# A change to a kernel

A Trainium2 kernel in Tile for eight cores. Each change is traced through the code before it is run; then its result is given, and at the end why.

## The inputs

From the reference program:

~~~python
kernel_name = 'mk_adj_preln_d2_adj_r2_09d77f'
~~~

The reference program's inputs, by name, type and shape, before any split over the cores:

~~~text
x: bfloat16 [32, 256, 128]
adj: bfloat16 [256, 256]
L0_gnn_W: bfloat16 [128, 128]
L0_gnn_a: bfloat16 [256, 1]
L1_gnn_Wg0: bfloat16 [128, 128]
L1_gnn_bg0: bfloat16 [128]
L1_gnn_Wg1: bfloat16 [128, 128]
L1_gnn_bg1: bfloat16 [128]
L1_gnn_Wih: bfloat16 [4, 512, 128]
L1_gnn_Whh: bfloat16 [4, 512, 128]
L1_gnn_bih: bfloat16 [4, 512]
L1_gnn_bhh: bfloat16 [4, 512]
~~~

## The kernel

This version passes the check below.

~~~python
from concourse import bass, mybir
from concourse.libnrt import PhysicalAddress
from concourse.replica_groups import get_dma_mask_from_physical, logical_to_physical_core_id
from concourse.masks import make_identity
BF = mybir.dt.bfloat16
F32 = mybir.dt.float32
ALU = mybir.AluOpType
ACT = mybir.ActivationFunctionType
AX = mybir.AxisListType
EPS = 1e-5
NB = 4
WIN = {1: 256, 2: 128, 3: 86, 4: 64}
def input_shard_spec():
    return {"x": (("core_a", "core_b", "hbm"), None, None)}
def kernel(tc, ins, outs):
    nc = tc.nc
    out = outs[0]
    x = ins["x"]
    P = nc.tensor
    V = nc.vector
    S = nc.scalar
    G = nc.gpsimd
    with (
        tc.sbuf_pool(name="const", bufs=1) as cp,
        tc.sbuf_pool(name="act", bufs=4) as ap,
        tc.sbuf_pool(name="lstm", bufs=2) as lp,
        tc.tile_pool(name="psf", bufs=4, space=bass.MemoryType.PSUM) as pf,
        tc.tile_pool(name="psl", bufs=4, space=bass.MemoryType.PSUM) as pl,
    ):
        def c_tile(shape, dt, name):
            return cp.tile(shape, dt, name=name, tag=name)
        xs = [c_tile([128, 2, 128], BF, f"x{b}") for b in range(NB)]
        w_sb = c_tile([128, 128], BF, "w_sb")
        a_sb = c_tile([128, 2], BF, "a_sb")
        adj = c_tile([128, 2, 256], BF, "adj")
        wg = c_tile([128, 2, 128], BF, "wg")
        bgc = c_tile([128, 2, 128], BF, "bgc")
        wih = c_tile([128, 4, 4, 128], BF, "wih")
        whh = c_tile([128, 4, 4, 128], BF, "whh")
        bt = c_tile([128, 4, 128], BF, "bt")
        G.memset(bt[:], 0.0)
        ident = c_tile([128, 128], BF, "ident")
        make_identity(nc, ident[:])
        for b in range(NB):
            nc.sync.dma_start(out=xs[b][:], in_=x[b, :, :].rearrange("(p s) f -> p s f", s=2))
        S.dma_start(out=w_sb[:], in_=ins["L0_gnn_W"][:, :])
        S.dma_start(out=a_sb[:], in_=ins["L0_gnn_a"][:, :].rearrange("(k o) u -> o (k u)", k=2))
        S.dma_start(out=adj[:], in_=ins["adj"][:, :].rearrange("(p s) m -> p s m", s=2))
        for k, nm in enumerate(["L1_gnn_Wg0", "L1_gnn_Wg1"]):
            nc.sync.dma_start(out=wg[:, k, :], in_=ins[nm][:, :])
        for k, nm in enumerate(["L1_gnn_bg0", "L1_gnn_bg1"]):
            nc.sync.dma_start(out=bgc[:, k, :], in_=ins[nm][:].partition_broadcast(128))
        S.dma_start(out=wih[:], in_=ins["L1_gnn_Wih"][:, :, :].rearrange("w (q k) f -> q w k f", k=4))
        nc.sync.dma_start(out=whh[:], in_=ins["L1_gnn_Whh"][:, :, :].rearrange("w (q k) f -> q w k f", k=4))
        nc.sync.dma_start(out=bt[0:4, :, :], in_=ins["L1_gnn_bih"][:, :].rearrange("w (g r) -> g w r", g=4))
        nc.sync.dma_start(out=bt[4:8, :, :], in_=ins["L1_gnn_bhh"][:, :].rearrange("w (g r) -> g w r", g=4))
        mhalf = c_tile([128, 2], F32, "mhalf")
        G.memset(mhalf[:], -0.5)
        sel = c_tile([128, 4], BF, "sel")
        G.tensor_tensor(sel[:], ident[:, 0:4], ident[:, 4:8], ALU.add)
        E = c_tile([128, 4, 256], BF, "E")
        for slot, gate in enumerate((0, 1, 3, 2)):
            G.tensor_copy(E[:, slot, :], sel[:, gate:gate + 1].to_broadcast([128, 256]))
        maskb = c_tile([128, 2, 2, 128], BF, "maskb")
        V.tensor_scalar(
            maskb[:], adj[:].rearrange("p s (q t) -> p s t q", t=2), 0.0, -1e30, ALU.is_equal, ALU.mult
        )
        wt_ps = pf.tile([128, 128], BF, name="wt_ps", tag="f")
        P.transpose(wt_ps[:], w_sb[:], ident[:])
        wt = c_tile([128, 128], BF, "wt")
        V.tensor_copy(wt[:], wt_ps[:])
        a12_ps = pf.tile([128, 384], F32, name="a12_ps", tag="f")
        P.matmul(a12_ps[:, 0:256], wt[:], a_sb[:, 0:1].to_broadcast([128, 256]), start=True, stop=True)
        P.matmul(a12_ps[:, 256:384], wt[:], a_sb[:, 1:2].to_broadcast([128, 128]), start=True, stop=True)
        a12 = c_tile([128, 384], BF, "a12")
        V.tensor_copy(a12[:], a12_ps[:])
        A1 = a12[:, 0:256]
        A2 = a12[:, 256:384]
        adjT = c_tile([128, 2, 256], BF, "adjT")
        adjT_ps = pf.tile([128, 2, 2, 128], BF, name="adjT_ps", tag="f")
        for s2 in range(2):
            for s in range(2):
                P.transpose(adjT_ps[:, s2, s, :], adj[:, s, s2::2], ident[:])
        V.tensor_copy(adjT[:].rearrange("j k (p s) -> j k s p", s=2), adjT_ps[:])
        rb = c_tile([128, 2, 256], BF, "rb")
        rb_ps = pf.tile([128, 2, 256], F32, name="rb_ps", tag="f")
        for k in range(2):
            for s2 in range(2):
                P.matmul(rb_ps[:, k, :], bgc[:, k, :], adjT[:, s2, :], start=(s2 == 0), stop=(s2 == 1))
        V.tensor_copy(rb[:], rb_ps[:])
        wT = {}
        for nm, w, first in (("ih", wih, 0), ("hh", whh, 1)):
            t = c_tile([128, 4, 4, 128], BF, f"wT_{nm}")
            wT[nm] = t
            for w0 in range(0, 4, 2):
                ws = [q for q in (w0, w0 + 1) if q >= first]
                ps = pf.tile([128, 2, 4, 128], BF, name="wt4_ps", tag="f")
                for q in ws:
                    for k in range(4):
                        P.transpose(ps[:, q - w0, k, :], w[:, q, k, :], ident[:])
                for q in ws:
                    S.copy(
                        t[:, q, :, :].rearrange("f g (r k) -> f k g r", k=4),
                        ps[:, q - w0, :, :].rearrange("f k (g r) -> f k g r", g=4),
                    )
        def layernorm(src, dst, relu):
            st = ap.tile([128, 6], F32, name="st", tag="st")
            V.bn_stats(st[:], src.rearrange("p s f -> p f s"))
            rstd = ap.tile([128, 2], F32, name="rstd", tag="rstd")
            st3 = st[:].rearrange("p (s k) -> p s k", s=2)
            var = ap.tile([128, 2], F32, name="var", tag="var")
            G.tensor_scalar(var[:], st3[:, :, 2], 1.0 / 128, EPS, ALU.mult, ALU.add)
            G.tensor_tensor(rstd[:], var[:], mhalf[:], ALU.pow)
            for s in range(2):
                V.tensor_scalar(
                    dst[:, s, :], src[:, s, :], st3[:, s, 1:2], rstd[:, s:s + 1], ALU.subtract, ALU.mult
                )
            if relu:
                V.tensor_scalar(dst, dst, 0.0, None, ALU.max)
        ys, hTs, obs = [], [], []
        last_exp = None
        for b in range(NB):
            xt = xs[b][:]
            hn = ap.tile([128, 2, 128], BF, name="hn", tag="hn")
            layernorm(xt, hn[:], False)
            hT_ps = pf.tile([128, 2, 128], BF, name="hT_ps", tag="f")
            for s in range(2):
                P.transpose(hT_ps[:, s, :], hn[:, s, :], ident[:])
            hT = ap.tile([128, 2, 128], BF, name="hT", tag="hT")
            V.tensor_scalar(hT[:], hT_ps[:], 0.0, None, ALU.max)
            hTf = hT[:].rearrange("f s p -> f (s p)")
            wh_ps = pf.tile([128, 2, 128], F32, name="wh_ps", tag="f")
            for s in range(2):
                P.matmul(wh_ps[:, s, :], hT[:, s, :], w_sb[:], start=True, stop=True)
            wh = ap.tile([128, 2, 129], BF, name="wh", tag="wh")
            G.memset(wh[:, :, 128:129], 1.0)
            S.copy(wh[:, :, 0:128], wh_ps[:])
            z_ps = pf.tile([128, 2, 256], F32, name="z_ps", tag="f")
            for s in range(2):
                P.matmul(z_ps[:, s, :], ident[:], maskb[:, s, :, :].rearrange("p a b -> p (a b)"), start=True, stop=False)
                P.matmul(z_ps[:, s, :], hT[:, s, :], A1, start=False, stop=False)
                P.matmul(z_ps[:, s, :], A2, hTf, start=False, stop=True)
            zn = ap.tile([128, 2, 256], F32, name="zn", tag="zn")
            nmx = ap.tile([128, 2], F32, name="nmx", tag="nmx")
            for s in range(2):
                V.tensor_scalar(
                    zn[:, s, :], z_ps[:, s, :], -0.2, 3e38, ALU.mult, ALU.min, accum_out=nmx[:, s:s + 1]
                )
            nm = ap.tile([128, 2], F32, name="nm", tag="nm")
            V.scalar_tensor_tensor(nm[:], nmx[:], 5.0, nmx[:], ALU.mult, ALU.min)
            e = ap.tile([128, 2, 256], F32, name="e", tag="e")
            V.scalar_tensor_tensor(e[:], zn[:], -1.0, z_ps[:], ALU.mult, ALU.max)
            pr = ap.tile([128, 2, 256], BF, name="pr", tag="pr")
            for s in range(2):
                last_exp = S.activation(pr[:, s, :], e[:, s, :], ACT.Exp, bias=nm[:, s:s + 1])
            pT_ps = pf.tile([128, 2, 2, 128], BF, name="pT_ps", tag="f")
            for s2 in range(2):
                for s in range(2):
                    P.transpose(pT_ps[:, s2, s, :], pr[:, s, s2 * 128:(s2 + 1) * 128], ident[:])
            pT = ap.tile([128, 2, 2, 128], BF, name="pT", tag="pT")
            V.tensor_copy(pT[:], pT_ps[:])
            at_ps = pf.tile([128, 2, 129], F32, name="at_ps", tag="f")
            for s in range(2):
                for s2 in range(2):
                    P.matmul(at_ps[:, s, :], pT[:, s2, s, :], wh[:, s2, :], start=(s2 == 0), stop=(s2 == 1))
            rinv = ap.tile([128, 2], F32, name="rinv", tag="rinv")
            V.reciprocal(rinv[:], at_ps[:, :, 128])
            y = c_tile([128, 2, 128], BF, f"y{b}")
            ys.append(y)
            for s in range(2):
                V.scalar_tensor_tensor(
                    y[:, s, :], at_ps[:, s, 0:128], rinv[:, s:s + 1], xt[:, s, :], ALU.mult, ALU.add
                )
            h2 = ap.tile([128, 2, 128], BF, name="h2", tag="h2")
            layernorm(y[:], h2[:], True)
            t1_ps = pf.tile([128, 256], F32, name="t1_ps", tag="f")
            for s in range(2):
                P.matmul(t1_ps[:], h2[:, s, :], adjT[:, s, :], start=(s == 0), stop=(s == 1))
            t1 = ap.tile([128, 256], BF, name="t1", tag="t1")
            S.copy(t1[:], t1_ps[:])
            g1_ps = pf.tile([128, 256], F32, name="g1_ps", tag="f")
            P.matmul(g1_ps[:], wg[:, 0, :], t1[:], start=True, stop=False)
            P.matmul(g1_ps[:], ident[:], rb[:, 0, :], start=False, stop=True)
            g1 = ap.tile([128, 256], BF, name="g1", tag="g1")
            V.tensor_scalar(g1[:], g1_ps[:], 0.0, None, ALU.max)
            u2_ps = pf.tile([128, 2, 128], F32, name="u2_ps", tag="f")
            for s in range(2):
                P.matmul(u2_ps[:, s, :], g1[:, s::2], wg[:, 1, :], start=True, stop=True)
            u2 = ap.tile([128, 2, 128], BF, name="u2", tag="u2")
            S.copy(u2[:], u2_ps[:])
            g2_ps = pf.tile([128, 256], F32, name="g2_ps", tag="f")
            for s in range(2):
                P.matmul(g2_ps[:], u2[:, s, :], adjT[:, s, :], start=(s == 0), stop=False)
            P.matmul(g2_ps[:], ident[:], rb[:, 1, :], start=False, stop=True)
            hp = c_tile([128, 264], BF, f"hp{b}")
            hTs.append(hp)
            G.memset(hp[:, 256:264], 0.0)
            V.tensor_scalar(hp[:, 0:256], g2_ps[:], 0.0, None, ALU.max)
        def wsl(nm, w, gate):
            return wT[nm][:, w - 1, gate, :]
        GATE = (0, 1, 3, 2)
        def lstm_p1(b):
            hp = hTs[b]
            io_ps = pl.tile([128, 2, 256], F32, name="io_ps", tag="l")
            g_ps = pl.tile([128, 256], F32, name="g_ps", tag="l")
            for dst, slot in ((g_ps[:], 3), (io_ps[:, 0, :], 0), (io_ps[:, 1, :], 2)):
                P.matmul(dst, bt[:, 0, :], E[:, slot, :], start=True, stop=False)
                P.matmul(dst, wsl("ih", 1, GATE[slot]), hp[:, 0:256], start=False, stop=True)
            T = lp.tile([128, 4, 256], BF, name="T1", tag=f"T1_{b}")
            S.activation(T[:, 2, :], g_ps[:], ACT.Tanh)
            sig = S.activation(T[:, 0:2, :], io_ps[:], ACT.Sigmoid)
            V.tensor_tensor(T[:, 3, :], T[:, 0, :], T[:, 2, :], ALU.mult)
            th = lp.tile([128, 256], BF, name="th", tag=f"th_{b}")
            S.activation(th[:], T[:, 3, :], ACT.Tanh)
            V.tensor_tensor(hp[:, 0:256], T[:, 1, :], th[:], ALU.mult)
        state = {}
        def lstm_step(b, p, t):
            hp = hTs[b]
            N = WIN[p]
            nw = 256 // p
            first, last = t == 0, t == p - 1
            xin = hp[:, t:t + p * (N - 1) + 1:p]
            ps = pl.tile([128, 4, 128], F32, name="ls_ps", tag="l")
            ps = ps[:, :, :].rearrange("p a b -> p (a b)")[:, 0:4 * N].rearrange("p (a b) -> p a b", a=4)
            slots = (0, 2, 3) if first else (0, 1, 2, 3)
            nmm = len(slots) * (1 if first else 2)
            P.matmul(ps, bt[:, p - 1, :], E[:, :, 0:N], start=True, stop=False)
            k = 0
            parts = [("ih", xin)] + ([] if first else [("hh", state[b][0])])
            for nm, rhs in parts:
                for slot in slots:
                    k += 1
                    P.matmul(ps[:, slot, :], wsl(nm, p, GATE[slot]), rhs, start=False, stop=(k == nmm))
            T = lp.tile([128, 5, N], BF, name="T", tag=f"T{p}_{b}") if first else state[b][1]
            if first:
                S.activation(T[:, 0::2, :][:, 0:2, :], ps[:, 0::2, :], ACT.Sigmoid)
            else:
                S.activation(T[:, 0:3, :], ps[:, 0:3, :], ACT.Sigmoid)
            S.activation(T[:, 3, :], ps[:, 3, :], ACT.Tanh)
            Tn = lp.tile([128, 5, N], BF, name="T", tag=f"T{p}_{b}")
            c = Tn[:, 4, :]
            if first:
                V.tensor_tensor(c, T[:, 0, :], T[:, 3, :], ALU.mult)
            else:
                uv = lp.tile([128, 2, N], BF, name="uv", tag=f"uv{p}_{b}")
                V.tensor_tensor(uv[:], T[:, 0:2, :], T[:, 3:5, :], ALU.mult)
                V.tensor_tensor(c, uv[:, 0, :], uv[:, 1, :], ALU.add)
            th = lp.tile([128, N], BF, name="th", tag=f"th{p}_{b}")
            S.activation(th[:], c, ACT.Tanh)
            if last:
                V.tensor_tensor(hp[:, p - 1:p - 1 + p * (nw - 1) + 1:p], T[:, 2, 0:nw], th[:, 0:nw], ALU.mult)
            else:
                h = lp.tile([128, N], BF, name="h", tag=f"h{p}_{b}")
                V.tensor_tensor(h[:], T[:, 2, :], th[:], ALU.mult)
                state[b] = (h[:], Tn)
        for b in range(NB):
            lstm_p1(b)
        for p in (2, 3, 4):
            for t in range(p):
                for b in range(NB):
                    lstm_step(b, p, t)
        for b in range(NB):
            o_ps = pf.tile([128, 2, 128], BF, name="o_ps", tag="f")
            for s in range(2):
                P.transpose(o_ps[:, s, :], hTs[b][:, s:256:2], ident[:])
            ob = c_tile([128, 256], BF, f"ob{b}")
            obs.append(ob)
            V.tensor_tensor(ob[:].rearrange("p (s f) -> p s f", s=2), o_ps[:], ys[b][:], ALU.add)
        alls = [c_tile([128, 7, 256], BF, f"all{b}") for b in range(NB)]
        outv = out[:, :, :].rearrange("(r b) (p s) f -> b p r (s f)", b=NB, s=2)
        with tc.collective(
            replica_groups=[list(range(8))], shared_outs=[t[:] for t in alls], sems=NB
        ) as cc:
            for arm in tc.SwitchCoreId([mybir.EngineType.Pool, mybir.EngineType.SP], n=128):
                rank = arm.logical % 8
                if rank == 0:
                    cc.wait_entry_barrier(synchronizes=[])
                    for b in range(NB):
                        nc.sync.dma_start(out=outv[b, :, 0, :], in_=obs[b][:])
                    for b in range(NB):
                        tot = 0
                        for r in range(1, 8):
                            src = logical_to_physical_core_id(arm.logical + r)
                            m = get_dma_mask_from_physical(src, arm.pa.phys)
                            tot += bin(m).count("1")
                        cc.wait_inc(cc.sems[b], tot, acquire=[alls[b][:]])
                        nc.sync.dma_start(out=outv[b, :, 1:8, :], in_=alls[b][:])
                else:
                    dst = logical_to_physical_core_id(arm.logical - rank)
                    pa = PhysicalAddress.from_phys(dst)
                    m = get_dma_mask_from_physical(arm.pa.phys, dst)
                    for b in range(NB):
                        cc.remote_dma(
                            alls[b][:, rank - 1, :], obs[b][:], remote_sem=cc.sems[b],
                            pid=pa.pnc, routing_id=pa.rid, dma_engine_mask=m,
                        )
~~~

## The check

Each version is built for the chip and then run in the instruction-level simulator with its race detector on. The run must end, and the outputs must be finite and agree with the reference within bounds. A version can fail by a data race, a semaphore race, a deadlock, NaN or inf, wrong values, a read of memory that it has not written, or a refusal by the build. The simulator fills memory that was never written with NaN and refuses most reads of bytes that still belong to an earlier tile. Tile gives a tile its slot at its first write; tiles of one tag take their slots in the order in which the code first writes them, while other ready work may be reordered; a deadlock over slots is found when the kernel is built.

## Change 1, to the kernel above

~~~diff
--- before.py
+++ after.py
@@ -20,15 +20,16 @@
     V = nc.vector
     S = nc.scalar
     G = nc.gpsimd
+    NoSync = mybir.DependencyInfo(mybir.DependencyClass.NoSync, mybir.DependencyReason.DATA)
     with (
         tc.sbuf_pool(name="const", bufs=1) as cp,
-        tc.sbuf_pool(name="act", bufs=4) as ap,
         tc.sbuf_pool(name="lstm", bufs=2) as lp,
-        tc.tile_pool(name="psf", bufs=4, space=bass.MemoryType.PSUM) as pf,
-        tc.tile_pool(name="psl", bufs=4, space=bass.MemoryType.PSUM) as pl,
+        tc.tile_pool(name="ps", bufs=2, space=bass.MemoryType.PSUM) as pp,
     ):
         def c_tile(shape, dt, name):
             return cp.tile(shape, dt, name=name, tag=name)
+        def ps_tile(b, shape, dt, name):
+            return pp.tile(shape, dt, name=name, tag=f"q{b}")
         xs = [c_tile([128, 2, 128], BF, f"x{b}") for b in range(NB)]
         w_sb = c_tile([128, 128], BF, "w_sb")
         a_sb = c_tile([128, 2], BF, "a_sb")
@@ -38,63 +39,86 @@
         wih = c_tile([128, 4, 4, 128], BF, "wih")
         whh = c_tile([128, 4, 4, 128], BF, "whh")
         bt = c_tile([128, 4, 128], BF, "bt")
-        G.memset(bt[:], 0.0)
+        mhalf = c_tile([128, 2], F32, "mhalf")
+        G.memset(mhalf[:], -0.5)
         ident = c_tile([128, 128], BF, "ident")
         make_identity(nc, ident[:])
-        for b in range(NB):
-            nc.sync.dma_start(out=xs[b][:], in_=x[b, :, :].rearrange("(p s) f -> p s f", s=2))
+        G.memset(bt[:], 0.0)
+        def tok(ap):
+            return ap.rearrange("(q h s) f -> h q (s f)", h=2, s=2)
+        def load_x(b):
+            for h in range(2):
+                nc.sync.dma_start(
+                    out=xs[b][64 * h:64 * h + 64, :, :].rearrange("p s f -> p (s f)"), in_=tok(x[b, :, :])[h]
+                )
+        load_x(0)
         S.dma_start(out=w_sb[:], in_=ins["L0_gnn_W"][:, :])
         S.dma_start(out=a_sb[:], in_=ins["L0_gnn_a"][:, :].rearrange("(k o) u -> o (k u)", k=2))
-        S.dma_start(out=adj[:], in_=ins["adj"][:, :].rearrange("(p s) m -> p s m", s=2))
+        for h in range(2):
+            S.dma_start(
+                out=adj[64 * h:64 * h + 64, :, :].rearrange("p s f -> p (s f)"), in_=tok(ins["adj"][:, :])[h]
+            )
+        for b in range(1, NB):
+            load_x(b)
+        S.dma_start(out=wih[:], in_=ins["L1_gnn_Wih"][:, :, :].rearrange("w (q k) f -> q w k f", k=4))
         for k, nm in enumerate(["L1_gnn_Wg0", "L1_gnn_Wg1"]):
-            nc.sync.dma_start(out=wg[:, k, :], in_=ins[nm][:, :])
+            G.dma_start(out=wg[:, k, :], in_=ins[nm][:, :])
         for k, nm in enumerate(["L1_gnn_bg0", "L1_gnn_bg1"]):
-            nc.sync.dma_start(out=bgc[:, k, :], in_=ins[nm][:].partition_broadcast(128))
-        S.dma_start(out=wih[:], in_=ins["L1_gnn_Wih"][:, :, :].rearrange("w (q k) f -> q w k f", k=4))
+            G.dma_start(out=bgc[:, k, :], in_=ins[nm][:].partition_broadcast(128))
+        G.dma_start(out=bt[0:4, :, :], in_=ins["L1_gnn_bih"][:, :].rearrange("w (g r) -> g w r", g=4))
+        G.dma_start(out=bt[4:8, :, :], in_=ins["L1_gnn_bhh"][:, :].rearrange("w (g r) -> g w r", g=4))
         nc.sync.dma_start(out=whh[:], in_=ins["L1_gnn_Whh"][:, :, :].rearrange("w (q k) f -> q w k f", k=4))
-        nc.sync.dma_start(out=bt[0:4, :, :], in_=ins["L1_gnn_bih"][:, :].rearrange("w (g r) -> g w r", g=4))
-        nc.sync.dma_start(out=bt[4:8, :, :], in_=ins["L1_gnn_bhh"][:, :].rearrange("w (g r) -> g w r", g=4))
-        mhalf = c_tile([128, 2], F32, "mhalf")
-        G.memset(mhalf[:], -0.5)
         sel = c_tile([128, 4], BF, "sel")
-        G.tensor_tensor(sel[:], ident[:, 0:4], ident[:, 4:8], ALU.add)
         E = c_tile([128, 4, 256], BF, "E")
-        for slot, gate in enumerate((0, 1, 3, 2)):
-            G.tensor_copy(E[:, slot, :], sel[:, gate:gate + 1].to_broadcast([128, 256]))
-        maskb = c_tile([128, 2, 2, 128], BF, "maskb")
-        V.tensor_scalar(
-            maskb[:], adj[:].rearrange("p s (q t) -> p s t q", t=2), 0.0, -1e30, ALU.is_equal, ALU.mult
-        )
-        wt_ps = pf.tile([128, 128], BF, name="wt_ps", tag="f")
-        P.transpose(wt_ps[:], w_sb[:], ident[:])
+        maskb = c_tile([128, 2, 2, 2, 64], BF, "maskb")
         wt = c_tile([128, 128], BF, "wt")
-        V.tensor_copy(wt[:], wt_ps[:])
-        a12_ps = pf.tile([128, 384], F32, name="a12_ps", tag="f")
-        P.matmul(a12_ps[:, 0:256], wt[:], a_sb[:, 0:1].to_broadcast([128, 256]), start=True, stop=True)
-        P.matmul(a12_ps[:, 256:384], wt[:], a_sb[:, 1:2].to_broadcast([128, 128]), start=True, stop=True)
         a12 = c_tile([128, 384], BF, "a12")
-        V.tensor_copy(a12[:], a12_ps[:])
         A1 = a12[:, 0:256]
         A2 = a12[:, 256:384]
         adjT = c_tile([128, 2, 256], BF, "adjT")
-        adjT_ps = pf.tile([128, 2, 2, 128], BF, name="adjT_ps", tag="f")
-        for s2 in range(2):
-            for s in range(2):
-                P.transpose(adjT_ps[:, s2, s, :], adj[:, s, s2::2], ident[:])
-        V.tensor_copy(adjT[:].rearrange("j k (p s) -> j k s p", s=2), adjT_ps[:])
         rb = c_tile([128, 2, 256], BF, "rb")
-        rb_ps = pf.tile([128, 2, 256], F32, name="rb_ps", tag="f")
-        for k in range(2):
+        wT = {nm: c_tile([128, 4, 4, 128], BF, f"wT_{nm}") for nm in ("ih", "hh")}
+        def consts():
+            wt_ps = ps_tile(1, [128, 128], BF, "wt_ps")
+            P.transpose(wt_ps[:], w_sb[:], ident[:])
+            S.copy(wt[:], wt_ps[:])
+            a12_ps = ps_tile(1, [128, 384], F32, "a12_ps")
+            P.matmul(a12_ps[:, 0:256], wt[:], a_sb[:, 0:1].to_broadcast([128, 256]), start=True, stop=True)
+            P.matmul(a12_ps[:, 256:384], wt[:], a_sb[:, 1:2].to_broadcast([128, 128]), start=True, stop=True)
+            S.copy(a12[:], a12_ps[:])
+            for s in range(2):
+                V.tensor_scalar(
+                    maskb[:, s, :, :, :], adj[:, s, :].rearrange("p (q h t) -> p t h q", h=2, t=2),
+                    0.0, -1e30, ALU.is_equal, ALU.mult,
+                )
+            yield
+            adjT_ps = ps_tile(3, [128, 2, 2, 128], BF, "adjT_ps")
             for s2 in range(2):
-                P.matmul(rb_ps[:, k, :], bgc[:, k, :], adjT[:, s2, :], start=(s2 == 0), stop=(s2 == 1))
-        V.tensor_copy(rb[:], rb_ps[:])
-        wT = {}
-        for nm, w, first in (("ih", wih, 0), ("hh", whh, 1)):
-            t = c_tile([128, 4, 4, 128], BF, f"wT_{nm}")
-            wT[nm] = t
-            for w0 in range(0, 4, 2):
-                ws = [q for q in (w0, w0 + 1) if q >= first]
-                ps = pf.tile([128, 2, 4, 128], BF, name="wt4_ps", tag="f")
+                for s in range(2):
+                    P.transpose(
+                        adjT_ps[:, s2, s, :], adj[:, s, :].rearrange("p (q h t) -> p t h q", h=2, t=2)[:, s2], ident[:]
+                    )
+            for s2 in range(2):
+                S.copy(
+                    adjT[:, s2, :].rearrange("j (q h s) -> j s h q", h=2, s=2),
+                    adjT_ps[:, s2, :, :].rearrange("j s (h q) -> j s h q", h=2),
+                )
+            G.tensor_tensor(sel[:], ident[:, 0:4], ident[:, 4:8], ALU.add)
+            for slot, gate in enumerate((0, 1, 3, 2)):
+                G.tensor_copy(E[:, slot, :], sel[:, gate:gate + 1].to_broadcast([128, 256]))
+            yield
+            rb_ps = ps_tile(3, [128, 2, 256], F32, "rb_ps")
+            for k in range(2):
+                for s2 in range(2):
+                    P.matmul(rb_ps[:, k, :], bgc[:, k, :], adjT[:, s2, :], start=(s2 == 0), stop=(s2 == 1))
+            S.copy(rb[:], rb_ps[:])
+            yield
+            i = 0
+            for nm, w, w0 in (("ih", wih, 0), ("hh", whh, 0), ("ih", wih, 2), ("hh", whh, 2)):
+                t = wT[nm]
+                ws = [q for q in (w0, w0 + 1) if q >= (nm == "hh")]
+                ps = ps_tile(3 - i % 2, [128, 2, 4, 128], BF, "wt4_ps")
+                i += 1
                 for q in ws:
                     for k in range(4):
                         P.transpose(ps[:, q - w0, k, :], w[:, q, k, :], ident[:])
@@ -103,171 +127,213 @@
                         t[:, q, :, :].rearrange("f g (r k) -> f k g r", k=4),
                         ps[:, q - w0, :, :].rearrange("f k (g r) -> f k g r", g=4),
                     )
-        def layernorm(src, dst, relu):
-            st = ap.tile([128, 6], F32, name="st", tag="st")
+                yield
+        def b_tile(b, shape, dt, name):
+            return c_tile(shape, dt, f"{name}_{b}")
+        def layernorm(b, src, dst, nm):
+            st = b_tile(b, [128, 6], F32, nm + "st")
             V.bn_stats(st[:], src.rearrange("p s f -> p f s"))
-            rstd = ap.tile([128, 2], F32, name="rstd", tag="rstd")
+            rstd = b_tile(b, [128, 2], F32, nm + "rstd")
             st3 = st[:].rearrange("p (s k) -> p s k", s=2)
-            var = ap.tile([128, 2], F32, name="var", tag="var")
+            var = b_tile(b, [128, 2], F32, nm + "var")
             G.tensor_scalar(var[:], st3[:, :, 2], 1.0 / 128, EPS, ALU.mult, ALU.add)
             G.tensor_tensor(rstd[:], var[:], mhalf[:], ALU.pow)
+            yield
             for s in range(2):
                 V.tensor_scalar(
                     dst[:, s, :], src[:, s, :], st3[:, s, 1:2], rstd[:, s:s + 1], ALU.subtract, ALU.mult
                 )
-            if relu:
-                V.tensor_scalar(dst, dst, 0.0, None, ALU.max)
-        ys, hTs, obs = [], [], []
-        last_exp = None
-        for b in range(NB):
+        GATE = (0, 1, 3, 2)
+        exps = []
+        sigs = []
+        def wsl(nm, w, gate):
+            return wT[nm][:, w - 1, gate, :]
+        def sigmoid(o, i):
+            sigs.append(S.activation(o, i, ACT.Sigmoid))
+        obs = [b_tile(b, [128, 256], BF, "ob") for b in range(NB)]
+        def attention(b, keep):
             xt = xs[b][:]
-            hn = ap.tile([128, 2, 128], BF, name="hn", tag="hn")
-            layernorm(xt, hn[:], False)
-            hT_ps = pf.tile([128, 2, 128], BF, name="hT_ps", tag="f")
+            hn = b_tile(b, [128, 2, 128], BF, "hn")
+            yield from layernorm(b, xt, hn[:], "a")
+            hT_ps = ps_tile(b, [128, 2, 128], BF, "hT_ps")
             for s in range(2):
                 P.transpose(hT_ps[:, s, :], hn[:, s, :], ident[:])
-            hT = ap.tile([128, 2, 128], BF, name="hT", tag="hT")
-            V.tensor_scalar(hT[:], hT_ps[:], 0.0, None, ALU.max)
+            hT = b_tile(b, [128, 2, 128], BF, "hT")
+            S.activation(hT[:], hT_ps[:], ACT.Relu)
             hTf = hT[:].rearrange("f s p -> f (s p)")
-            wh_ps = pf.tile([128, 2, 128], F32, name="wh_ps", tag="f")
+            yield
+            z_ps = ps_tile(b, [128, 2, 256], F32, "z_ps")
+            for s in range(2):
+                P.matmul(z_ps[:, s, :], ident[:], maskb[:, s, :, :, :].rearrange("p a b c -> p (a b c)"), start=True, stop=False)
+                P.matmul(z_ps[:, s, :], hT[:, s, :], A1, start=False, stop=False)
+                P.matmul(z_ps[:, s, :], A2, hTf, start=False, stop=True)
+            nmx = b_tile(b, [128, 2], F32, "nmx")
+            V.tensor_reduce(nmx[:], z_ps[:], axis=AX.X, op=ALU.max, negate=True)
+            nm = b_tile(b, [128, 2], F32, "nm")
+            V.scalar_tensor_tensor(nm[:], nmx[:], 0.2, nmx[:], ALU.mult, ALU.min)
+            yield
+            pr = b_tile(b, [128, 2, 2, 256], BF, "pr")
+            for s in range(2):
+                for k, sc in enumerate((1.0, 0.2)):
+                    exps.append(S.activation(pr[:, k, s, :], z_ps[:, s, :], ACT.Exp, bias=nm[:, s:s + 1], scale=sc))
+            wh_ps = ps_tile(b, [128, 2, 128], F32, "wh_ps")
             for s in range(2):
                 P.matmul(wh_ps[:, s, :], hT[:, s, :], w_sb[:], start=True, stop=True)
-            wh = ap.tile([128, 2, 129], BF, name="wh", tag="wh")
+            wh = b_tile(b, [128, 2, 129], BF, "wh")
             G.memset(wh[:, :, 128:129], 1.0)
             S.copy(wh[:, :, 0:128], wh_ps[:])
-            z_ps = pf.tile([128, 2, 256], F32, name="z_ps", tag="f")
-            for s in range(2):
-                P.matmul(z_ps[:, s, :], ident[:], maskb[:, s, :, :].rearrange("p a b -> p (a b)"), start=True, stop=False)
-                P.matmul(z_ps[:, s, :], hT[:, s, :], A1, start=False, stop=False)
-                P.matmul(z_ps[:, s, :], A2, hTf, start=False, stop=True)
-            zn = ap.tile([128, 2, 256], F32, name="zn", tag="zn")
-            nmx = ap.tile([128, 2], F32, name="nmx", tag="nmx")
-            for s in range(2):
-                V.tensor_scalar(
-                    zn[:, s, :], z_ps[:, s, :], -0.2, 3e38, ALU.mult, ALU.min, accum_out=nmx[:, s:s + 1]
-                )
-            nm = ap.tile([128, 2], F32, name="nm", tag="nm")
-            V.scalar_tensor_tensor(nm[:], nmx[:], 5.0, nmx[:], ALU.mult, ALU.min)
-            e = ap.tile([128, 2, 256], F32, name="e", tag="e")
-            V.scalar_tensor_tensor(e[:], zn[:], -1.0, z_ps[:], ALU.mult, ALU.max)
-            pr = ap.tile([128, 2, 256], BF, name="pr", tag="pr")
-            for s in range(2):
-                last_exp = S.activation(pr[:, s, :], e[:, s, :], ACT.Exp, bias=nm[:, s:s + 1])
-            pT_ps = pf.tile([128, 2, 2, 128], BF, name="pT_ps", tag="f")
+            pm = b_tile(b, [128, 2, 256], BF, "pm")
+            V.tensor_tensor(pm[:], pr[:, 0, :, :], pr[:, 1, :, :], ALU.max)
+            keep.update(pm=pm, wh=wh)
+        def gnn(b, keep):
+            xt = xs[b][:]
+            pm, wh = keep["pm"], keep["wh"]
+            pT_ps = ps_tile(b, [128, 2, 2, 128], BF, "pT_ps")
             for s2 in range(2):
                 for s in range(2):
-                    P.transpose(pT_ps[:, s2, s, :], pr[:, s, s2 * 128:(s2 + 1) * 128], ident[:])
-            pT = ap.tile([128, 2, 2, 128], BF, name="pT", tag="pT")
+                    P.transpose(pT_ps[:, s2, s, :], pm[:, s, s2 * 128:(s2 + 1) * 128], ident[:])
+            pT = b_tile(b, [128, 2, 2, 128], BF, "pT")
             V.tensor_copy(pT[:], pT_ps[:])
-            at_ps = pf.tile([128, 2, 129], F32, name="at_ps", tag="f")
+            yield
+            at_ps = ps_tile(b, [128, 2, 129], F32, "at_ps")
             for s in range(2):
                 for s2 in range(2):
                     P.matmul(at_ps[:, s, :], pT[:, s2, s, :], wh[:, s2, :], start=(s2 == 0), stop=(s2 == 1))
-            rinv = ap.tile([128, 2], F32, name="rinv", tag="rinv")
+            rinv = b_tile(b, [128, 2], F32, "rinv")
             V.reciprocal(rinv[:], at_ps[:, :, 128])
-            y = c_tile([128, 2, 128], BF, f"y{b}")
-            ys.append(y)
+            y = b_tile(b, [128, 2, 128], BF, "y")
             for s in range(2):
                 V.scalar_tensor_tensor(
                     y[:, s, :], at_ps[:, s, 0:128], rinv[:, s:s + 1], xt[:, s, :], ALU.mult, ALU.add
                 )
-            h2 = ap.tile([128, 2, 128], BF, name="h2", tag="h2")
-            layernorm(y[:], h2[:], True)
-            t1_ps = pf.tile([128, 256], F32, name="t1_ps", tag="f")
+            keep["y"] = y
+            yield
+            h2 = b_tile(b, [128, 2, 128], BF, "h2")
+            yield from layernorm(b, y[:], h2[:], "b")
+            V.tensor_scalar(h2[:], h2[:], 0.0, None, ALU.max)
+            yield
+            t1_ps = ps_tile(b, [128, 256], F32, "t1_ps")
             for s in range(2):
                 P.matmul(t1_ps[:], h2[:, s, :], adjT[:, s, :], start=(s == 0), stop=(s == 1))
-            t1 = ap.tile([128, 256], BF, name="t1", tag="t1")
+            t1 = b_tile(b, [128, 256], BF, "t1")
             S.copy(t1[:], t1_ps[:])
-            g1_ps = pf.tile([128, 256], F32, name="g1_ps", tag="f")
+            yield
+            g1_ps = ps_tile(b, [128, 256], F32, "g1_ps")
             P.matmul(g1_ps[:], wg[:, 0, :], t1[:], start=True, stop=False)
             P.matmul(g1_ps[:], ident[:], rb[:, 0, :], start=False, stop=True)
-            g1 = ap.tile([128, 256], BF, name="g1", tag="g1")
+            g1 = b_tile(b, [128, 256], BF, "g1")
             V.tensor_scalar(g1[:], g1_ps[:], 0.0, None, ALU.max)
-            u2_ps = pf.tile([128, 2, 128], F32, name="u2_ps", tag="f")
-            for s in range(2):
-                P.matmul(u2_ps[:, s, :], g1[:, s::2], wg[:, 1, :], start=True, stop=True)
-            u2 = ap.tile([128, 2, 128], BF, name="u2", tag="u2")
+            yield
+            u2_ps = ps_tile(b, [128, 2, 128], F32, "u2_ps")
+            for s in range(2):
+                P.matmul(
+                    u2_ps[:, s, :], g1[:].rearrange("f (q h s) -> f s h q", h=2, s=2)[:, s], wg[:, 1, :],
+                    start=True, stop=True,
+                )
+            u2 = b_tile(b, [128, 2, 128], BF, "u2")
             S.copy(u2[:], u2_ps[:])
-            g2_ps = pf.tile([128, 256], F32, name="g2_ps", tag="f")
+            yield
+            g2_ps = ps_tile(b, [128, 256], F32, "g2_ps")
             for s in range(2):
                 P.matmul(g2_ps[:], u2[:, s, :], adjT[:, s, :], start=(s == 0), stop=False)
             P.matmul(g2_ps[:], ident[:], rb[:, 1, :], start=False, stop=True)
-            hp = c_tile([128, 264], BF, f"hp{b}")
-            hTs.append(hp)
+            hp = b_tile(b, [128, 264], BF, "hp")
             G.memset(hp[:, 256:264], 0.0)
             V.tensor_scalar(hp[:, 0:256], g2_ps[:], 0.0, None, ALU.max)
-        def wsl(nm, w, gate):
-            return wT[nm][:, w - 1, gate, :]
-        GATE = (0, 1, 3, 2)
-        def lstm_p1(b):
-            hp = hTs[b]
-            io_ps = pl.tile([128, 2, 256], F32, name="io_ps", tag="l")
-            g_ps = pl.tile([128, 256], F32, name="g_ps", tag="l")
+            keep["hp"] = hp
+            yield
+        def lstm(b, keep):
+            hp = keep["hp"]
+            g_ps = ps_tile(b, [128, 256], F32, "g_ps")
+            io_ps = ps_tile(b, [128, 2, 256], F32, "io_ps")
             for dst, slot in ((g_ps[:], 3), (io_ps[:, 0, :], 0), (io_ps[:, 1, :], 2)):
                 P.matmul(dst, bt[:, 0, :], E[:, slot, :], start=True, stop=False)
                 P.matmul(dst, wsl("ih", 1, GATE[slot]), hp[:, 0:256], start=False, stop=True)
-            T = lp.tile([128, 4, 256], BF, name="T1", tag=f"T1_{b}")
+            T = b_tile(b, [128, 4, 256], BF, "T1")
             S.activation(T[:, 2, :], g_ps[:], ACT.Tanh)
-            sig = S.activation(T[:, 0:2, :], io_ps[:], ACT.Sigmoid)
+            sigmoid(T[:, 0:2, :], io_ps[:])
             V.tensor_tensor(T[:, 3, :], T[:, 0, :], T[:, 2, :], ALU.mult)
-            th = lp.tile([128, 256], BF, name="th", tag=f"th_{b}")
+            th = b_tile(b, [128, 256], BF, "th1")
             S.activation(th[:], T[:, 3, :], ACT.Tanh)
             V.tensor_tensor(hp[:, 0:256], T[:, 1, :], th[:], ALU.mult)
-        state = {}
-        def lstm_step(b, p, t):
-            hp = hTs[b]
-            N = WIN[p]
-            nw = 256 // p
-            first, last = t == 0, t == p - 1
-            xin = hp[:, t:t + p * (N - 1) + 1:p]
-            ps = pl.tile([128, 4, 128], F32, name="ls_ps", tag="l")
-            ps = ps[:, :, :].rearrange("p a b -> p (a b)")[:, 0:4 * N].rearrange("p (a b) -> p a b", a=4)
-            slots = (0, 2, 3) if first else (0, 1, 2, 3)
-            nmm = len(slots) * (1 if first else 2)
-            P.matmul(ps, bt[:, p - 1, :], E[:, :, 0:N], start=True, stop=False)
+            yield
+            for p in (2, 3, 4):
+                h = None
+                for t in range(p):
+                    N = WIN[p]
+                    nw = 256 // p
+                    first, last = t == 0, t == p - 1
+                    xin = hp[:, t:t + p * (N - 1) + 1:p]
+                    ps = ps_tile(b, [128, 4 * N], F32, "ls_ps")[:].rearrange("p (a b) -> p a b", a=4)
+                    slots = (0, 2, 3) if first else (0, 1, 2, 3)
+                    nmm = len(slots) * (1 if first else 2)
+                    P.matmul(ps, bt[:, p - 1, :], E[:, :, 0:N], start=True, stop=False)
+                    k = 0
+                    parts = [("ih", xin)] + ([] if first else [("hh", h)])
+                    for nm, rhs in parts:
+                        for slot in slots:
+                            k += 1
+                            P.matmul(ps[:, slot, :], wsl(nm, p, GATE[slot]), rhs, start=False, stop=(k == nmm))
+                    if first:
+                        T = lp.tile([128, 5, N], BF, name="T", tag=f"T{p}_{b}")
+                        sigmoid(T[:, 0::2, :][:, 0:2, :], ps[:, 0::2, :])
+                    else:
+                        sigmoid(T[:, 0:3, :], ps[:, 0:3, :])
+                    S.activation(T[:, 3, :], ps[:, 3, :], ACT.Tanh)
+                    Tn = lp.tile([128, 5, N], BF, name="T", tag=f"T{p}_{b}")
+                    c = Tn[:, 4, :]
+                    if first:
+                        V.tensor_tensor(c, T[:, 0, :], T[:, 3, :], ALU.mult)
+                    else:
+                        uv = lp.tile([128, 2, N], BF, name="uv", tag=f"uv{p}_{b}")
+                        V.tensor_tensor(uv[:], T[:, 0:2, :], T[:, 3:5, :], ALU.mult)
+                        V.tensor_tensor(c, uv[:, 0, :], uv[:, 1, :], ALU.add)
+                    th = lp.tile([128, N], BF, name="th", tag=f"th{p}_{b}")
+                    S.activation(th[:], c, ACT.Tanh)
+                    if last:
+                        V.tensor_tensor(
+                            hp[:, p - 1:p - 1 + p * (nw - 1) + 1:p], T[:, 2, 0:nw], th[:, 0:nw], ALU.mult
+                        )
+                    else:
+                        hh = lp.tile([128, N], BF, name="h", tag=f"h{p}_{b}")
+                        V.tensor_tensor(hh[:], T[:, 2, :], th[:], ALU.mult)
+                        h = hh[:]
+                    T = Tn
+                    yield
+            o_ps = ps_tile(b, [128, 2, 128], BF, "o_ps")
+            for s in range(2):
+                P.transpose(o_ps[:, s, :], hp[:, 0:256].rearrange("f (q h s) -> f s h q", h=2, s=2)[:, s], ident[:])
+            V.tensor_tensor(obs[b][:].rearrange("p (s f) -> p s f", s=2), o_ps[:], keep["y"][:], ALU.add)
+            yield
+        keeps = [{} for _ in range(NB)]
+        cgen = consts()
+        def rounds(gens, offs=0):
+            live = list(gens)
             k = 0
-            parts = [("ih", xin)] + ([] if first else [("hh", state[b][0])])
-            for nm, rhs in parts:
-                for slot in slots:
-                    k += 1
-                    P.matmul(ps[:, slot, :], wsl(nm, p, GATE[slot]), rhs, start=False, stop=(k == nmm))
-            T = lp.tile([128, 5, N], BF, name="T", tag=f"T{p}_{b}") if first else state[b][1]
-            if first:
-                S.activation(T[:, 0::2, :][:, 0:2, :], ps[:, 0::2, :], ACT.Sigmoid)
-            else:
-                S.activation(T[:, 0:3, :], ps[:, 0:3, :], ACT.Sigmoid)
-            S.activation(T[:, 3, :], ps[:, 3, :], ACT.Tanh)
-            Tn = lp.tile([128, 5, N], BF, name="T", tag=f"T{p}_{b}")
-            c = Tn[:, 4, :]
-            if first:
-                V.tensor_tensor(c, T[:, 0, :], T[:, 3, :], ALU.mult)
-            else:
-                uv = lp.tile([128, 2, N], BF, name="uv", tag=f"uv{p}_{b}")
-                V.tensor_tensor(uv[:], T[:, 0:2, :], T[:, 3:5, :], ALU.mult)
-                V.tensor_tensor(c, uv[:, 0, :], uv[:, 1, :], ALU.add)
-            th = lp.tile([128, N], BF, name="th", tag=f"th{p}_{b}")
-            S.activation(th[:], c, ACT.Tanh)
-            if last:
-                V.tensor_tensor(hp[:, p - 1:p - 1 + p * (nw - 1) + 1:p], T[:, 2, 0:nw], th[:, 0:nw], ALU.mult)
-            else:
-                h = lp.tile([128, N], BF, name="h", tag=f"h{p}_{b}")
-                V.tensor_tensor(h[:], T[:, 2, :], th[:], ALU.mult)
-                state[b] = (h[:], Tn)
-        for b in range(NB):
-            lstm_p1(b)
-        for p in (2, 3, 4):
-            for t in range(p):
-                for b in range(NB):
-                    lstm_step(b, p, t)
-        for b in range(NB):
-            o_ps = pf.tile([128, 2, 128], BF, name="o_ps", tag="f")
-            for s in range(2):
-                P.transpose(o_ps[:, s, :], hTs[b][:, s:256:2], ident[:])
-            ob = c_tile([128, 256], BF, f"ob{b}")
-            obs.append(ob)
-            V.tensor_tensor(ob[:].rearrange("p (s f) -> p s f", s=2), o_ps[:], ys[b][:], ALU.add)
+            while any(g is not None for g in live):
+                for i, g in enumerate(live):
+                    if g is not None and k >= i * offs:
+                        try:
+                            next(g)
+                        except StopIteration:
+                            live[i] = None
+                k += 1
+                yield
+        def drain(g):
+            for _ in g:
+                pass
+        att = rounds([attention(b, keeps[b]) for b in range(NB)])
+        next(att)
+        next(cgen)
+        drain(att)
+        drain(cgen)
+        drain(rounds([gnn(b, keeps[b]) for b in range(NB)]))
+        drain(rounds([lstm(b, keeps[b]) for b in range(NB)]))
+        for sg in sigs:
+            for ex in exps[-4:]:
+                tc.add_manual_dep(sg.ins, ex.ins.name, NoSync, reason="act table")
         alls = [c_tile([128, 7, 256], BF, f"all{b}") for b in range(NB)]
-        outv = out[:, :, :].rearrange("(r b) (p s) f -> b p r (s f)", b=NB, s=2)
+        outv = out[:, :, :].rearrange("(r b) (q h s) f -> b h q r (s f)", b=NB, h=2, s=2)
         with tc.collective(
             replica_groups=[list(range(8))], shared_outs=[t[:] for t in alls], sems=NB
         ) as cc:
@@ -276,7 +342,8 @@
                 if rank == 0:
                     cc.wait_entry_barrier(synchronizes=[])
                     for b in range(NB):
-                        nc.sync.dma_start(out=outv[b, :, 0, :], in_=obs[b][:])
+                        for h in range(2):
+                            nc.sync.dma_start(out=outv[b, h, :, 0, :], in_=obs[b][64 * h:64 * h + 64, :])
                     for b in range(NB):
                         tot = 0
                         for r in range(1, 8):
@@ -284,7 +351,10 @@
                             m = get_dma_mask_from_physical(src, arm.pa.phys)
                             tot += bin(m).count("1")
                         cc.wait_inc(cc.sems[b], tot, acquire=[alls[b][:]])
-                        nc.sync.dma_start(out=outv[b, :, 1:8, :], in_=alls[b][:])
+                        for h in range(2):
+                            nc.sync.dma_start(
+                                out=outv[b, h, :, 1:8, :], in_=alls[b][64 * h:64 * h + 64, :, :]
+                            )
                 else:
                     dst = logical_to_physical_core_id(arm.logical - rank)
                     pa = PhysicalAddress.from_phys(dst)
~~~

### Trace

1. The hunks in order.
   - Pools: `act`, `psf` and `psl` go; one PSUM pool `ps` comes, `bufs=2`, tags `q0`..`q3`.
   - Loads: `x` and `adj` are split by `tok` into two 64-partition DMAs; `wg`, `bgc`, `bt` move to the GpSimd queue.
   - `consts` becomes a generator; `maskb` is 5-D; `adjT` uses three-dim views; four evacuations move to ScalarE.
   - `layernorm`, `attention`, `gnn`, `lstm` become generators with per-`b` tiles of one use each.
   - Softmax becomes the max of two exponentials.
   - `add_manual_dep` edges run between `sigs` and `exps[-4:]`.
   - `outv` and the output DMAs are split by `h`.

2. PSUM space. Four tags times two slots is 8 banks, all there are. The largest tiles are `z_ps` (2·256·4 = 2048 bytes), `rb_ps` 2048, `io_ps` 2048, `wt4_ps` (2·4·128·2 = 2048) and `ls_ps` at N=128 (512·4 = 2048). At N=86 `ls_ps` takes 1376. Each fits one 2 KiB bank.

3. Could the slots of one tag deadlock? The start is `next(att)`, `next(cgen)`, `drain(att)`, `drain(cgen)`. The first `next(att)` stops each attention at the yield inside `layernorm`, with no PSUM tile written. Then q1 sees `wt_ps`, `a12_ps`, then `hT_ps`, `z_ps`, `wh_ps` of b=1. `hT_ps` needs the `wt_ps` copy; `z_ps` needs the `a12` copy; `wh_ps` needs the Relu that read `hT_ps`. All these are earlier in the code.
   In q3, `adjT_ps` follows `wh_ps` of b=3 and needs `z_ps` released by four `Exp`s that need only `nm`. `rb_ps` needs `wh_ps` copied. `3 - i % 2` gives q3, q2, q3, q2 for the weight tiles. In `lstm`, `g_ps` follows `g2_ps`, and `io_ps` takes the bank of `g2_ps` after `hp` is written, which the `g_ps` matmul needs anyway. No tile waits on a later one.

4. Are names written before they are read? `maskb`, `a12`, `wt` come in the first part of `consts`, before the first `z_ps` matmul. `adjT`, `rb`, `sel`, `E`, `wT` come in `drain(cgen)`, before `gnn` and `lstm`. `keep.update(pm=pm, wh=wh)` runs after the last yield of `attention`, in the `next` that ends it, so `drain(att)` reaches it. `keep["y"]` and `keep["hp"]` are set before their yields. Tags such as `ast_0` and `bst_0` differ, so no const slot is shared by two tiles.
   For `("hh", whh, 0)`, `ws` is `[1]`, and both transpose and copy loop over `ws`; the unwritten half of `ps` is never read.

5. Token layout. `tok` maps row 4q+2h+s to half h, row q, columns (s f). Partition p = 64h+q and slot s therefore hold token 4q+2h+s. `hTf` has columns s·128+64h+q. `maskb[:, s, t, h, q]` takes column 4q+2h+t of `adj`, flattened as (t h q): the same order. For token 6 (q=1, h=1, s=0) both give column 65. The transposes of `pm` take blocks of 128 by `s2`, in partition order, which is what `wh[:, s2, :]` has.

6. `adjT`. For `s2`, the transpose input is `[128, 2, 64]`, columns of type t=s2 in (h q) order, so partition j of the output is token 4q+2h+s2. The copy sends `j s h q` to natural row 4q+2h+s. `t1` contracts `h2[:, s, :]` with `adjT[:, s, :]`: same j. `g1` is in natural order; `u2` regroups by s and (h q), so it matches `adjT` for `g2`. `hp` is natural, as the windows need. `o_ps` regroups it to the layout of `y`. The orders agree throughout.

7. Legality of the three-dim stationary views. In `adj[:, s, :].rearrange(...)[:, s2]` the steps are 2 then 4 elements, count 2 by 64: 128 columns. By the Trainium skill's SBUF page an operand takes partitions from dim 0 and later dims are element steps along the partition, which this keeps. Whether the builder compares a `[128, 2, 64]` input with a `[128, 128]` output by rank is not printed; that stays a small risk for `transpose` and for the `u2` matmul.

8. Softmax. `negate=True` gives `nmx` = −m, where m is the row maximum. `nm` = min(0.2·−m, −m) = −leaky(m). The two activations give exp(z−leaky(m)) and exp(0.2z−leaky(m)); their max is exp(leaky(z)−leaky(m)). For m = 3, z = −2: exponents −5 and −3.4, max at −3.4, which is −0.4−3. For m = −1, z = −2: nm = 0.2, exponents −1.8 and −0.2, max −0.2, which is −0.4+0.2. Neither exponent exceeds 0.
   A masked entry gives about −1e30 or −2e29, hence 0. Could a row be wholly masked? Then nm is about 2e29, and 0.2·z+nm may leave a rounding residue of order 1e22, since the Trainium skill's ScalarE page gives scale and bias one fused rounding. That would end in infinity or a zero sum. The drawn `adj` is not printed; this is possible only for a node with no neighbour, itself included.

9. Accumulation groups. `z_ps` runs s=0 to its stop before s=1 starts, so clearing the bank's bits harms nothing. `io_ps[:, 0, :]` finishes before `io_ps[:, 1, :]` starts. `ls_ps` has one start over all 4N columns, then adds. The PSUM page's warning about two open groups does not apply.

10. LSTM tiles. For p=2: `T` takes slot 0, `Tn` slot 1 at its row 4, and the next `Tn` takes slot 0 after the `h` product has read `T[:, 2, :]`. `T = Tn` carries the cell. At t=1, rows 0..3 are written by sigmoid and tanh and row 4 at t=0, so `T[:, 3:5, :]` is whole. For p=3, t=2, `xin` ends at element 257, inside the 264 with zeros at 256..263.

11. Manual edges. Each `sg` gets the names of the four `Exp`s of b=3, which precede it in the code and on ScalarE. Read as sigmoid after exp, the edges add no cycle; the opposite reading would make one through `pm`. The call keeps an instruction object and another's name, which fits the object depending on the name.

12. DMA and collective. The GpSimd loads go into `bt[0:4]` and `bt[4:8]` after `G.memset(bt[:])`, an overlap that Tile tracks. `outv[b, h, :, 0, :]` is `[64, 256]`, matching `obs[b][64 * h:64 * h + 64, :]`; with 1:8 both sides are `[64, 7, 256]`. `wait_inc` with `tot` still precedes both reads of `alls[b]`. Remote writes and their counts are unchanged.

13. Weighing. No ordering, slot or layout fault was found. The riskiest new access is the regrouped `adjT` and its readers, closed by the copy `"j (q h s) -> j s h q"` agreeing with `tok`. What remains is a refusal of the three-dim stationary views, the edge direction, and a wholly masked row. The forecast is a pass.

Verdict before the run: it passes the check (chance of passing: 83 in 100).

### Result

The version was refused by the build.

~~~text
AssertionError: matmul: the stationary operand (lhsT) lowers to [[512, 128], [2, 2], [4, 64]], which must be a [K, M] pattern with exactly one free dimension (got 3 dims including the partition dim); slice or rearrange lhsT so its free dims merge (the compiler back end: "RHS AP can only have one free dimension")
~~~

## Trying a fix

Step 7 left this open: the printed `[[512, 128], [2, 2], [4, 64]]` is `adj` (row 512) under `"p (q h t) -> p t h q"`, fed to `P.transpose` as the stationary operand. The same two-step view reaches `u2_ps` through `g1` and `o_ps` through `hp`. Each needs its (h q) order laid out contiguously first.

~~~diff
--- before.py
+++ after.py
@@ -93,9 +93,15 @@
                 )
             yield
+            adjr = c_tile([128, 2, 2, 128], BF, "adjr")
+            for s in range(2):
+                V.tensor_copy(
+                    adjr[:, s, :, :].rearrange("p t (h q) -> p t h q", h=2),
+                    adj[:, s, :].rearrange("p (q h t) -> p t h q", h=2, t=2),
+                )
             adjT_ps = ps_tile(3, [128, 2, 2, 128], BF, "adjT_ps")
             for s2 in range(2):
                 for s in range(2):
                     P.transpose(
-                        adjT_ps[:, s2, s, :], adj[:, s, :].rearrange("p (q h t) -> p t h q", h=2, t=2)[:, s2], ident[:]
+                        adjT_ps[:, s2, s, :], adjr[:, s, s2, :], ident[:]
                     )
             for s2 in range(2):
@@ -222,11 +228,15 @@
             P.matmul(g1_ps[:], wg[:, 0, :], t1[:], start=True, stop=False)
             P.matmul(g1_ps[:], ident[:], rb[:, 0, :], start=False, stop=True)
-            g1 = b_tile(b, [128, 256], BF, "g1")
-            V.tensor_scalar(g1[:], g1_ps[:], 0.0, None, ALU.max)
+            g1 = b_tile(b, [128, 2, 128], BF, "g1")
+            V.tensor_scalar(
+                g1[:].rearrange("f s (h q) -> f s h q", h=2),
+                g1_ps[:].rearrange("f (q h s) -> f s h q", h=2, s=2),
+                0.0, None, ALU.max,
+            )
             yield
             u2_ps = ps_tile(b, [128, 2, 128], F32, "u2_ps")
             for s in range(2):
                 P.matmul(
-                    u2_ps[:, s, :], g1[:].rearrange("f (q h s) -> f s h q", h=2, s=2)[:, s], wg[:, 1, :],
+                    u2_ps[:, s, :], g1[:, s, :], wg[:, 1, :],
                     start=True, stop=True,
                 )
@@ -301,7 +311,12 @@
                     T = Tn
                     yield
+            hr = b_tile(b, [128, 2, 128], BF, "hr")
+            V.tensor_copy(
+                hr[:].rearrange("f s (h q) -> f s h q", h=2),
+                hp[:, 0:256].rearrange("f (q h s) -> f s h q", h=2, s=2),
+            )
             o_ps = ps_tile(b, [128, 2, 128], BF, "o_ps")
             for s in range(2):
-                P.transpose(o_ps[:, s, :], hp[:, 0:256].rearrange("f (q h s) -> f s h q", h=2, s=2)[:, s], ident[:])
+                P.transpose(o_ps[:, s, :], hr[:, s, :], ident[:])
             V.tensor_tensor(obs[b][:].rearrange("p (s f) -> p s f", s=2), o_ps[:], keep["y"][:], ALU.add)
             yield
~~~

All three stationary operands become contiguous rows of 128 elements, with one free dimension, in the (h q) order that `adjT`, `g2` and `y` expect. The new tiles hold 1024 bytes for `adjr` and 4·512 for `hr` per partition, with one writer group each and no PSUM slot. The permuted copies have the same rank as the `maskb` write, which was built before the refused line. The direction of the manual edges and a wholly masked row remain as risks; a pass is likelier. Chance of passing: 77 in 100.

The patched version passed the check.

The run confirms that one free dimension per stationary operand is accepted in all three places; it tested them together, and the patched version was not run on a chip. The patch cures the fault for the check and keeps the token layout. It gives up the direct reads: `adjr` and `hr` each put a copy before their transposes. "Each needs its (h q) order laid out contiguously" is too strong: one constant step per operand is enough, as in the earlier `adj[:, s, s2::2]`.

## Why change 1 failed

The rule comes from the message: the stationary operand of a plain matmul (not DoubleRow) must lower to exactly one free dimension. A transpose is a matmul with the data stationary, so the rule reaches `P.transpose`.

Two free dimensions merge when the outer step equals the inner step times the inner count. Here that would be 4·64 = 256, and the step of h is 2. In (q h) order the same columns merge to step 2, count 128; the earlier kernel's `adj[:, s, s2::2]`, `g1[:, s::2]` and `hTs[b][:, s:256:2]` had that form.

On a chip. The build refuses this version, so no program exists and nothing reaches a chip.

The trace in hindsight. Step 7 had the right place and the right numbers, "the steps are 2 then 4 elements, count 2 by 64", then asked the wrong question: whether ranks of input and output are compared. It cited the rule on partitions, which does not decide how many free dimensions a stationary operand may have, and left the rest as "a small risk". Whether the pair merges was not computed. It also did not name the `o_ps` transposes, which step 6 had described. That three stationary operands lost their single step was visible in the diff before the run. Step 1 was also too broad, though the refusal does not turn on it: not every tile of `lstm` has one use, since `T`, `uv`, `th` and `h` of the windows 2 to 4 still come from `lp` and share two slots per tag, as step 10 uses.

Step 13 named the regrouped `adjT` and its readers the riskiest new access, though `adjT` is only ever a moving operand, and still forecast a pass. The patched version leaves the softmax of step 8 and the edges of step 11 as they were, and it passed, so neither failed the check with the drawn inputs.

To carry over. When a change permutes the columns of the stationary operand of a plain matmul (not DoubleRow) or of a TensorE transpose's input, write out its step and count pairs and check that the free dimensions merge into one: the outer step must equal inner step times inner count.
